# A change to a kernel

A Trainium2 kernel in raw Bass. Each change is traced through the code before it is run; then its result is given, and at the end why.

## The inputs

From the reference program:

~~~python
kernel_name = 'mk_gps_d2_gnn_r16_7a3985'
~~~

The reference program's inputs, by name, type and shape:

~~~text
x: float32 [3125, 256]
src: int32 [100000]
dst: int32 [100000]
edge_type_8: int32 [100000]
L0_gnn_W0: float32 [256, 256]
L0_gnn_b0: float32 [256]
L0_gnn_g0: float32 [256]
L0_gnn_beta0: float32 [256]
L0_gnn_W1: float32 [256, 256]
L0_gnn_b1: float32 [256]
L0_gnn_g1: float32 [256]
L0_gnn_beta1: float32 [256]
L0_mix_Wqkv: float32 [256, 768]
L0_mix_Wout: float32 [256, 256]
L0_mix_gamma: float32 [256]
L0_ffn_Wr: float32 [256, 8]
L0_ffn_br: float32 [8]
L0_ffn_ln_g: float32 [8, 256]
L0_ffn_ln_b: float32 [8, 256]
L0_ffn_W1: float32 [8, 256, 1024]
L0_ffn_b1: float32 [8, 1024]
L0_ffn_W2: float32 [8, 1024, 256]
L0_ffn_b2: float32 [8, 256]
L1_gnn_W: float32 [8, 256, 256]
L1_gnn_attn_src: float32 [8, 32]
L1_gnn_attn_dst: float32 [8, 32]
L1_mix_wq: float32 [256, 256]
L1_mix_wk: float32 [256, 256]
L1_mix_wv: float32 [256, 256]
L1_mix_wo: float32 [256, 256]
L1_mix_bo: float32 [256]
L1_mix_ln_k_g: float32 [64]
L1_mix_ln_k_b: float32 [64]
L1_mix_ln_v_g: float32 [64]
L1_mix_ln_v_b: float32 [64]
L1_ffn_router_w1: float32 [256, 128]
L1_ffn_router_b1: float32 [128]
L1_ffn_router_w2: float32 [128, 6]
L1_ffn_router_b2: float32 [6]
L1_ffn_expert_w1: float32 [6, 256, 256]
L1_ffn_expert_b1: float32 [6, 256]
L1_ffn_expert_w2: float32 [6, 256, 256]
L1_ffn_expert_b2: float32 [6, 256]
L1_ffn_expert_w3: float32 [6, 256, 256]
L1_ffn_expert_b3: float32 [6, 256]
~~~

## The kernel

This version passes the check below. Parts that the changes do not touch are left out, as marked.

~~~python
from contextlib import ExitStack, contextmanager
import numpy as np
import concourse.bass as bass
from concourse import mybir
F32 = mybir.dt.float32
BF16 = mybir.dt.bfloat16
I32 = mybir.dt.int32
I16 = mybir.dt.int16
ALU = mybir.AluOpType
ACT = mybir.ActivationFunctionType
AX = mybir.AxisListType.X
ds = bass.ds
P = 128
N, E, D = 3125, 100000, 256
KT = D // P
NT = -(-N // P)
NP = NT * P
# ... lines 18 to 20 left out
NC = NQ * QC
ROWS = 112
GRP = NC // ROWS
R = 8
# ... lines 25 to 28 left out
NW = NP // WIN
RUNS = 16
# ... lines 31 to 41 left out
DEEP = 4
RW = D + 1 + 8
# ... lines 44 to 49 left out
def tiles(eng, n, step):
    with eng.Fori(0, n // 2) as i:
        step(i * 2, 0)
        step(i * 2 + 1, 1)
    if n % 2:
        step(n - 1, 0)
def chain(eng, sem, base):
    count = [0]
    def link(ins):
        count[0] += 1
        ins.then_inc(sem, 1)
        eng.wait_ge(sem, base + count[0])
    return link
# ... lines 63 to 103 left out
    def sb(self, ctx, name, shape, dt=F32):
        return ctx.enter_context(self.nc.sbuf_tensor(name, shape, dt))[(slice(None),) * len(shape)]
    def ps(self, ctx, name, shape, dt=F32):
        return ctx.enter_context(self.nc.psum_tensor(name, shape, dt))[(slice(None),) * len(shape)]
def load_inputs(g, c, targets, keys):
    nc, io = g.nc, g.io
    with ExitStack() as ctx:
# ... lines 111 to 114 left out
        rows16 = g.sb(ctx, "rows_dst16", [P, GRP, P], I16)
        edge16 = g.sb(ctx, "ends_dst16", [1, 2], I16)
        keys16 = g.sb(ctx, "rows_key16", [P, GRP, P], I16)
        tail16 = g.sb(ctx, "tail_key16", [KSPAN, P], I16)
# ... lines 119 to 129 left out
        trips = g.sb(ctx, "span_trips", [1, NW], I32)
# ... lines 131 to 133 left out
        with nc.Block() as block:
# ... lines 135 to 165 left out
            def _(act):
                for dst, name in ((c.ident, "c_ident"), (c.nodes, "c_nodes"), (c.head32, "c_head32"),
# ... lines 168 to 194 left out
            def _(v):
                link = chain(v, dve, 0)
# ... lines 197 to 226 left out
                link(nc.vector.tensor_reduce(lo[:, :], rowsf["dst"][:, :, :], AX, ALU.min))
                for k, (w, m) in enumerate(c.windows):
                    nw = m.shape[2]
                    link(nc.vector.memset(m[:, :, :], 0.0))
                    for j in range(GRP):
                        with_in = c.scr[0:ROWS, 0, 0:nw]
                        other = c.scr[0:ROWS, 1, 0:nw]
                        link(nc.vector.tensor_scalar(with_in, c.winedge[0:ROWS, k, 0, 0:nw],
                                                     hi[0:ROWS, j:j + 1], None, ALU.is_le))
                        link(nc.vector.scalar_tensor_tensor(
                            out=other, in0=c.winedge[0:ROWS, k, 1, 0:nw], scalar=lo[0:ROWS, j:j + 1],
                            in1=with_in, op0=ALU.is_ge, op1=ALU.mult))
                        for a in range(2):
                            link(nc.vector.scalar_tensor_tensor(
                                out=m[0:ROWS, a, :], in0=other, scalar=step_of[0:ROWS, k, a, j:j + 1],
                                in1=m[0:ROWS, a, :], op0=ALU.mult, op1=ALU.max))
                    nc.vector.memset(c.scr[0:1, 2, 0:1], 0.0).then_inc(ranged, 1)
                for k, (w, m) in enumerate(c.windows[0:2]):
                    nw = m.shape[2]
                    v.wait_ge(pool, k + 1)
                    b = c.bounds[k]
                    f = c.scr[0:1, 0:4, 0:nw]
                    n = (NQ, NPAIR)[k]
                    link(nc.vector.tensor_scalar(f[:, 0, :], m[0:1, 0, :], -1.0, float(n), ALU.mult, ALU.add))
                    link(nc.vector.tensor_scalar(f[:, 0, :], f[:, 0, :], float(n - 2), None, ALU.min))
                    link(nc.vector.scalar_tensor_tensor(out=f[:, 1, :], in0=f[:, 0, :], scalar=2.0,
                                                        in1=m[0:1, 1, :], op0=ALU.add, op1=ALU.max))
                    link(nc.vector.tensor_tensor(f[:, 2, :], f[:, 1, :], f[:, 0, :], ALU.subtract))
                    link(nc.vector.tensor_tensor_scan(out=f[:, 3, :], data0=c.ones[0:1, 0:nw],
                                                      data1=f[:, 2, :], initial=0.0,
                                                      op0=ALU.mult, op1=ALU.add))
                    link(nc.vector.tensor_copy(b[0:1, 0, :], f[:, 0, :]))
                    link(nc.vector.tensor_copy(b[0:1, 1, :], f[:, 1, :]))
                    link(nc.vector.tensor_tensor(f[:, 2, :], f[:, 3, :], f[:, 1, :], ALU.subtract))
                    link(nc.vector.tensor_copy(b[0:1, 2, :], f[:, 2, :]))
                    link(nc.vector.tensor_copy(b[0:1, 3, :], f[:, 3, :]))
                    link(nc.vector.tensor_scalar(f[:, 2, HALF:nw], f[:, 2, HALF:nw], f[:, 3, HALF - 1:HALF],
                                                 None, ALU.subtract))
                    link(nc.vector.tensor_copy(b[0:1, 4, :], f[:, 2, :]))
                for n, ((w, m), (span, streams, b)) in enumerate(zip(c.windows[2:], c.spans)):
                    nw = m.shape[2]
                    v.wait_ge(pool, n + 3)
                    f = c.scr[0:1, 0:4, 0:nw]
                    link(nc.vector.tensor_scalar(f[:, 0, :], m[0:1, 0, :], -1.0, float(NC), ALU.mult, ALU.add))
                    link(nc.vector.tensor_scalar(f[:, 0, :], f[:, 0, :], float(NC - 1), None, ALU.min))
                    link(nc.vector.scalar_tensor_tensor(out=f[:, 1, :], in0=f[:, 0, :], scalar=1.0,
                                                        in1=m[0:1, 1, :], op0=ALU.add, op1=ALU.max))
                    link(nc.vector.tensor_copy(b[0:1, 0, :], f[:, 0, :]))
                    link(nc.vector.tensor_tensor(f[:, 1, :], f[:, 1, :], f[:, 0, :], ALU.subtract))
                    link(nc.vector.tensor_scalar(f[:, 2, :], f[:, 1, :], 1.0 / span, 0.4, ALU.mult, ALU.add))
                    link(nc.vector.tensor_copy(trips[:, 0:nw], f[:, 2, :]))
                    link(nc.vector.tensor_copy(f[:, 2, :], trips[:, 0:nw]))
                    link(nc.vector.scalar_tensor_tensor(out=f[:, 3, :], in0=f[:, 2, :], scalar=float(span),
                                                        in1=f[:, 1, :], op0=ALU.mult, op1=ALU.is_lt))
                    link(nc.vector.tensor_tensor(f[:, 2, :], f[:, 2, :], f[:, 3, :], ALU.add))
                    if b is c.spans[2][2]:
                        link(nc.vector.tensor_reduce(c.scr[0:1, 1, 0:nw // DEEP],
                                                     f[:, 2, :].rearrange("p (q k) -> p q k", k=DEEP), AX, ALU.max))
                        nw = nw // DEEP
                        link(nc.vector.tensor_copy(c.scr[0:1, 2, 0:nw], c.scr[0:1, 1, 0:nw]))
                        f = c.scr[0:1, 0:4, 0:nw]
                        b = b[:, :, 0:nw]
                    link(nc.vector.tensor_copy(b[0:1, 1, :], f[:, 2, :]))
                    for k in range(streams):
                        link(nc.vector.tensor_tensor_scan(out=f[:, 3, k::streams], data0=c.ones[0:1, 0:nw // streams],
                                                          data1=f[:, 2, k::streams], initial=0.0,
                                                          op0=ALU.mult, op1=ALU.add))
                    link(nc.vector.tensor_tensor(f[:, 2, :], f[:, 3, :], f[:, 2, :], ALU.subtract))
                    link(nc.vector.tensor_scalar(f[:, 2, :], f[:, 2, :], 1.0, None, ALU.add))
                    link(nc.vector.tensor_copy(b[0:1, 2, :], f[:, 2, :]))
                v.wait_ge(loaded, 16 * 10)
def count_of(eng, at):
    return eng.value_load(at) & 0xFFFFF
def load_bounds(eng, b, w, n=NQ, counted=2):
    first = eng.value_load(b[0:1, 0, ds(w, 1)], min_val=0, max_val=n - 2)
# ... lines 302 to 314 stand in the diff
    firsts = [eng.value_load(b[0:1, 0, ds(q * DEEP + k, 1)]).with_bounds(min_val=0, max_val=NC - 1)
              for k in range(DEEP)] if starts else []
    trips = eng.value_load(b[0:1, 1, ds(q, 1)]).with_bounds(min_val=1, max_val=most)
    off = count_of(eng, b[0:1, 2, ds(q, 1)]).with_bounds(min_val=1, max_val=NW // DEEP * most)
    return firsts, trips, off
def load_steps(eng, b, n=NQ):
    return eng.value_load(b[0:1, 3, b.shape[2] - 1:b.shape[2]], min_val=2 * b.shape[2],
                          max_val=n * b.shape[2])
def count_edges(g, c, counts, cleared, staged):
    nc = g.nc
    with ExitStack() as ctx:
        hi = g.sb(ctx, "source_hi", [P, NC])
        lo = g.sb(ctx, "source_lo", [P, NC + SPAN])
        key = g.sb(ctx, "row_key", [P, NC + SPAN])
        oh_key = g.sb(ctx, "onehot_key", [P, 2, SPAN, P], BF16)
        oh_lo = g.sb(ctx, "onehot_lo", [P, 2, SPAN, LO], BF16)
        zero = g.sb(ctx, "zero_columns", [P, MMN], BF16)
        out = g.sb(ctx, "counts_out", [P, 2, 2, HALF_LO])
        blank = g.sb(ctx, "blank_rows", [P, PU, D])
        acc = g.ps(ctx, "counts_acc", [P, 2, 2, MMN])
        cleared_s, blank_s = g.sem("rows_cleared"), g.sem("blank_ready")
        link_s = g.sem("count_chain")
        onehots, used = ([g.sem(f"count_onehots_{s}{k}") for k in range(2)] for s in ("ready", "used"))
        summed, evac = g.sem("count_window_summed"), g.sem("count_window_read")
        zeroed = g.sem("count_zeros_ready")
        stored = [g.sem(f"counts_stored{k}") for k in range(2)]
        with nc.Block() as block:
            @block.gpsimd
            def _(pl):
                nc.gpsimd.memset(blank, 0.0).then_inc(blank_s, 1)
                pl.wait_ge(blank_s, 1)
                for t in cleared:
                    n = t.shape[0] // UNIT
                    with pl.Fori(0, n) as i:
                        pl.dma_start(t[ds(i * UNIT, UNIT), :].rearrange("(k p) d -> p k d", p=P),
                                     blank).then_inc(cleared_s, 16)
                for j in range(MSPAN):
                    pl.dma_start(staged[:, NC + j, :], blank.rearrange("p a d -> p (a d)")[:, 0:RW]).then_inc(cleared_s, 16)
                pl.wait_ge(cleared_s, 16 * (sum(t.shape[0] // UNIT for t in cleared) + MSPAN))
            @block.vector
            def _(v):
                link = chain(v, link_s, 0)
                nc.vector.memset(zero, 0.0).then_inc(zeroed, 1)
                nc.vector.memset(lo[:, NC:NC + SPAN], -1.0).then_inc(zeroed, 1)
                nc.vector.memset(key[:, NC:NC + SPAN], -1.0).then_inc(zeroed, 1)
                link(nc.vector.tensor_scalar(hi, c.src, float(LO), None, ALU.is_ge))
                for k in range(2, HI):
                    link(nc.vector.scalar_tensor_tensor(out=hi, in0=c.src, scalar=float(k * LO), in1=hi,
                                                        op0=ALU.is_ge, op1=ALU.add))
                link(nc.vector.scalar_tensor_tensor(out=lo[:, 0:NC], in0=hi, scalar=-float(LO), in1=c.src,
                                                    op0=ALU.mult, op1=ALU.add))
                link(nc.vector.scalar_tensor_tensor(out=key[:, 0:NC], in0=c.dst[:, 0:NC], scalar=float(HI), in1=hi,
                                                    op0=ALU.mult, op1=ALU.add))
                v.wait_ge(zeroed, 3)
                for s in used:
                    v.sem_inc(s, 1)
                def build(w, k, at, seen):
                    v.wait_ge(used[k], seen)
                    for j in range(SPAN):
                        nc.vector.tensor_scalar(oh_key[:, k, j, :], c.row_keys[:, ds(w * P, P)], key[:, ds(at + j, 1)],
                                                None, ALU.is_equal)
                        ins = nc.vector.tensor_scalar(oh_lo[:, k, j, :], c.nodes[:, 0:LO], lo[:, ds(at + j, 1)],
                                                      None, ALU.is_equal)
                    ins.then_inc(onehots[k], 1)
                def window(w, k):
                    first, trips, off = load_spans(v, c.spans[0], w)
                    with v.Fori(0, trips) as i:
                        build(w, k, (first + i * SPAN).with_bounds(min_val=0, max_val=NC - 1), off + i)
                tiles(v, NCW, window)
            @block.tensor
            def _(pe):
                pe.wait_ge(zeroed, 3)
                def add(k, seen):
                    pe.wait_ge(onehots[k], seen)
                    for j in range(SPAN):
# ... lines 390 to 394 left out
                def window(w, k):
                    first, trips, off = load_spans(pe, c.spans[0], w)
# ... lines 397 to 400 left out
                    with pe.Fori(0, trips) as i:
                        add(k, off + i)
# ... lines 403 to 406 left out
                tiles(pe, NCW, window)
            @block.scalar
            def _(act):
# ... lines 410 to 416 left out
                tiles(act, NCW, window)
            @block.sync
            def _(sp):
# ... lines 420 to 423 left out
                tiles(sp, NCW, window)
                for s in stored:
                    sp.wait_ge(s, 16 * (NCW // 2) + 16)
def statistics(g, name, src, mean, rstd):
    nc = g.nc
    with ExitStack() as ctx:
        st = g.sb(ctx, f"{name}_stats", [P, NT, 6])
        t = g.sb(ctx, f"{name}_tmp", [P, 3, NT])
        loop, link_s, var_s, root_s = (g.sem(f"{name}_{x}") for x in ("stats", "chain", "var", "root"))
        with nc.Block() as block:
            @block.vector
            def _(v):
                with v.Fori(0, NT) as i:
# ... lines 437 to 439 left out
                link = chain(v, link_s, 0)
# ... lines 441 to 451 left out
                nc.vector.reciprocal(rstd, t[:, 0, :]).then_inc(link_s, 1)
# ... lines 453 to 456 left out
def normalize(g, name, c, src, dst, gain=None, shift=None, silu=False, add_to=None):
    nc = g.nc
    with ExitStack() as ctx:
# ... lines 460 to 464 left out
        link_s, ready, done = (g.sem(f"{name}_{x}") for x in ("nchain", "affine", "silu"))
# ... lines 466 to 469 left out
        with nc.Block() as block:
            @block.vector
            def _(v):
                def step(i, b):
                    link = chain(v, link_s, i * links)
# ... lines 475 to 493 left out
                tiles(v, NT, step)
            if silu:
                @block.scalar
                def _(act):
# ... lines 498 to 505 left out
                    tiles(act, NT, step)
            if add_to is not None:
                @block.gpsimd
                def _(pl):
# ... lines 510 to 515 left out
                    tiles(pl, NT, step)
def aggregate(g, name, c, counts, xn, wt, bias, h):
    nc = g.nc
    with ExitStack() as ctx:
# ... lines 520 to 527 left out
        agg, staged, turned, copied, projected, written, link_s = (
            g.sem(f"{name}_{x}") for x in ("agg", "stg", "trn", "cpy", "prj", "wrt", "chn"))
        with nc.Block() as block:
            @block.sync
            def _(sp):
# ... lines 533 to 537 left out
                tiles(sp, NT, step)
            @block.tensor
            def _(pe):
# ... lines 541 to 563 left out
                with pe.Fori(0, NT // 2) as i:
# ... lines 565 to 570 left out
            def _(v):
                v.sem_inc(staged, 2)
                v.sem_inc(written, 2)
                def mean(t, b):
                    link = chain(v, link_s, t * 2)
# ... lines 576 to 587 left out
                with v.Fori(0, NT // 2) as i:
# ... lines 589 to 594 left out
            def _(act):
# ... lines 596 to 600 left out
                tiles(act, NT, step)
# ... lines 602 to 705 left out
def route(g, name, c, logits, ne, gates, softmax_of_top):
    nc = g.nc
    with ExitStack() as ctx:
# ... lines 709 to 717 left out
        with nc.Block() as block:
            @block.vector
            def _(v):
                link = chain(v, vch, 0)
# ... lines 722 to 735 left out
                link(nc.vector.tensor_tensor(same[:, :, :, :], other, own, ALU.is_equal))
# ... lines 737 to 750 left out
def token_slots(g, name, gates, ne, total_rows, slots, shares, ranges):
# ... lines 752 to 754 left out
    with ExitStack() as ctx:
# ... lines 756 to 766 left out
        loaded, filled, masked, summed, link_s = (
            g.sem(f"{name}_{s}") for s in ("loaded", "filled", "masked", "summed", "chain"))
        sh = [P, NT, ne]
        with nc.Block() as block:
# ... lines 771 to 787 left out
            def _(v):
                link = chain(v, link_s, 0)
# ... lines 790 to 819 left out
                for k in range(2):
                    link(nc.vector.tensor_copy(slots[:, k, :], sf[:, k, :, :].rearrange("p t o -> p (t o)")))
                    link(nc.vector.tensor_tensor(inc, a, sf[:, k, :, :].to_broadcast(sh), ALU.is_equal))
# ... lines 823 to 827 left out
class WideWeights:
# ... lines 829 to 834 left out
    def fetch(self, eng, e, b):
        w1, w2, b1 = self.dram
        eng.dma_start(self.w1[:, b, :, :], w1[ds(e, 1), :, :].rearrange("a (k p) n -> p (a k) n", p=P)
                      ).then_inc(self.loaded[b], 16)
        eng.dma_start(self.w2[:, b, :, :], w2[ds(e, 1), :, :].rearrange("a (k p) n -> p (a k) n", p=P)
                      ).then_inc(self.loaded[b], 16)
        eng.dma_start(self.b1[:, b, :], b1[ds(e, 1), :, :].rearrange("a p m -> p (a m)")
# ... lines 842 to 882 left out
def experts_wide(g, name, c, rows_in, rows_out, ranges, ne, weights, b2, hid, ln):
# ... lines 884 to 886 left out
    with ExitStack() as ctx:
# ... lines 888 to 895 left out
        py = g.ps(ctx, f"{name}_py", [P, PU, MMN])
# ... lines 897 to 899 left out
        def bounds(eng, e):
            return (eng.value_load(ranges[0:1, 0, ds(e, 1)], min_val=0, max_val=rows_out.shape[0] // UNIT - 1),
                    eng.value_load(ranges[0:1, 1, ds(e, 1)], min_val=1, max_val=rows_out.shape[0] // UNIT))
        def units(eng, e, body):
            first, end = bounds(eng, e)
            with eng.Fori(first, end) as u:
                body(u)
        with nc.Block() as block:
# ... lines 908 to 911 left out
            def _(sp):
# ... lines 913 to 917 left out
                total = sp.value_load(ranges[0:1, 1, ne - 1:ne], min_val=ne, max_val=rows_out.shape[0] // UNIT)
                with sp.Fori(0, total) as u:
# ... lines 920 to 926 left out
            def _(pe):
# ... lines 928 to 939 left out
                with pe.Fori(0, ne // 2) as i:
# ... lines 941 to 963 left out
            def _(v):
                with v.Fori(0, ne // 2) as i:
# ... lines 966 to 977 left out
            def _(act):
# ... lines 979 to 995 left out
                with act.Fori(0, last) as i:
# ... lines 997 to 1003 left out
def experts_deep(g, name, c, xT, x, gates, ne, w1, w2, w3, b1, b2, b3):
# ... lines 1005 to 1008 left out
    with ExitStack() as ctx:
# ... lines 1010 to 1017 left out
        py = g.ps(ctx, f"{name}_py", [P, 4, MMN])
# ... lines 1019 to 1023 left out
        def expert(eng, first, second, last, e, wb):
            first(e, 0, wb, MMN)
            def at(s, b, w, following):
                second(e, s, b, w)
                if following:
                    first(e, s + 1, 1 - b, following)
                last(e, s, b, w)
            with eng.Fori(0, looped) as i:
# ... lines 1032 to 1037 left out
        with nc.Block() as block:
            @block.sync
            def _(sp):
                sp.dma_start(b3s, b3.rearrange("(a e) d -> a e d", a=1).to_broadcast([P, ne, D])
                             ).then_inc(bias_in, 16)
                with sp.Fori(0, ne // 2) as i:
# ... lines 1044 to 1053 left out
            def _(pe):
# ... lines 1055 to 1062 left out
                with pe.Fori(0, ne // 2) as i:
                    for wb in range(2):
                        def first(e, s, b, w, wb=wb):
# ... lines 1066 to 1080 left out
                        expert(pe, first, second, last, i * 2 + wb, wb)
            @block.scalar
            def _(act):
                act.sem_inc(relu1, free_b)
                act.sem_inc(relu2, free_b)
                def first(e, s, b, w, wb):
# ... lines 1087 to 1095 left out
                with act.Fori(0, ne // 2) as i:
                    for wb in range(2):
                        act.wait_ge(wload[wb], (i + 1) * 80)
                        expert(act, lambda e, s, b, w: first(e, s, b, w, wb),
                               lambda e, s, b, w: second(e, s, b, w, wb), nothing, i * 2 + wb, wb)
            @block.vector
            def _(v):
# ... lines 1103 to 1118 left out
                with v.Fori(0, ne // 2) as i:
# ... lines 1120 to 1160 left out
def linear_context(g, name, c, xT, wqkv, neg_row, q, wout, m_out):
    nc = g.nc
    with ExitStack() as ctx:
# ... lines 1164 to 1175 left out
        with nc.Block() as block:
            @block.gpsimd
            def _(pl):
# ... lines 1179 to 1182 left out
                tiles(pl, NT, step)
            @block.tensor
            def _(pe):
# ... lines 1186 to 1202 left out
                def context(t, b, first, last):
# ... lines 1204 to 1206 left out
                    for m in range(KT):
                        f = slice(m * P, (m + 1) * P)
                        nc.tensor.matmul(pc[:, m, 0:P], vv[0:n, b, f], ek[0:n, b, f], start=first, stop=last)
                        mm = nc.tensor.matmul(pc[:, 2 + m, 0:1], ek[0:n, b, f], ones[0:n, 0:1],
                                              start=first, stop=last)
# ... lines 1212 to 1216 left out
                with pe.Fori(0, NT // 2 - 1) as i:
# ... lines 1218 to 1230 left out
            def _(act):
# ... lines 1232 to 1237 left out
                tiles(act, NT, step)
            @block.vector
            def _(v):
# ... lines 1241 to 1245 left out
                tiles(v, NT, step)
# ... lines 1247 to 1256 left out
def head_softmax(g, name, q, scale):
    nc = g.nc
    nh = D // 32
    with ExitStack() as ctx:
        m = g.sb(ctx, f"{name}_m", [P, NT * nh, 1])
        link_s, shifted, exped = (g.sem(f"{name}_{s}") for s in ("chain", "shifted", "exped"))
        qh = q.rearrange("p t (h d) -> p (t h) d", d=32)
        mb = m.to_broadcast([P, NT * nh, 32])
        with nc.Block() as block:
            @block.vector
            def _(v):
                link = chain(v, link_s, 0)
# ... lines 1269 to 1279 left out
def head_norms(g, name, kv, gain, shift):
    nc = g.nc
    nh = 2 * D // 64
    with ExitStack() as ctx:
        st = g.sb(ctx, f"{name}_st", [P, NT * nh, 6])
        t = g.sb(ctx, f"{name}_t", [P, 3, NT * nh])
        link_s, per_head, var, root = (g.sem(f"{name}_{s}") for s in ("chain", "stats", "var", "root"))
        kvh = kv.rearrange("p t (h d) -> p (t h) d", d=64)
        with g.block() as block:
            @block.vector
            def _(v):
# ... lines 1291 to 1294 left out
                link = chain(v, link_s, 0)
# ... lines 1296 to 1381 left out
def relation_tables(g, name, c, xn, wt, table, dst_rows):
# ... lines 1383 to 1385 left out
    with ExitStack() as ctx:
# ... lines 1387 to 1396 left out
        with nc.Block() as block:
            @block.gpsimd
            def _(pl):
# ... lines 1400 to 1402 left out
                tiles(pl, NT, step)
            @block.tensor
            def _(pe):
# ... lines 1406 to 1427 left out
                with pe.Fori(0, NT // 2) as i:
# ... lines 1429 to 1434 left out
            def _(act):
# ... lines 1436 to 1449 left out
                with act.Fori(0, NT // 2) as i:
# ... lines 1451 to 1456 left out
            def _(v):
# ... lines 1458 to 1469 left out
                tiles(v, NT, drain)
            @block.sync
            def _(sp):
                for s in stored:
                    sp.sem_inc(s, 32)
                def step(t, b):
                    sp.wait_ge(read_v, (t + 2) * (nb + 1 - half))
                    sp.dma_start(table[ds(t * P, P), :, :], out[:, b, :, :]).then_inc(stored[b], 16)
                    sp.dma_start(dst_rows[ds(t * P, P), :], near[:, b, :]).then_inc(stored[b], 16)
                tiles(sp, NT, step)
                sp.wait_ge(stored[0], 32 + 32 * (NT - NT // 2))
                sp.wait_ge(stored[1], 32 + 32 * (NT // 2))
def split_exactly(g, name, parts, src):
    nc = g.nc
    with ExitStack() as own:
        rest = g.sb(own, f"{name}_rest", list(src.shape))
        link_s = g.sem(f"{name}_chain")
        with nc.Block() as block:
            @block.vector
            def _(v):
                link = chain(v, link_s, 0)
# ... lines 1491 to 1495 left out
class TargetGather:
    def __init__(self, g, name, ctx, c, parts, cols):
        self.nc, self.c, self.parts, self.cols = g.nc, c, parts, cols
        self.oh = g.sb(ctx, f"{name}_oh", [P, QC, P], BF16)
# ... lines 1500 to 1504 left out
    def build(self, v, b, q, g0):
        v.wait_ge(self.turned, g0 + 1)
        for j in range(QC):
            ins = self.nc.vector.tensor_scalar(self.oh[:, j, :], self.c.nodes[:, ds(b * P, P)],
                                               self.c.dst[:, ds(q * QC + j, 1)], None, ALU.is_equal)
        ins.then_inc(self.onehot, 1)
    def turn(self, pe, g0):
        pe.wait_ge(self.onehot, g0 + 1)
        pe.wait_ge(self.copied, g0 + 1)
        for j in range(QC):
            mm = self.nc.tensor.transpose(self.pt[:, j * P:(j + 1) * P], self.oh[:, j, :], self.c.ident16)
# ... lines 1516 to 1526 left out
    def tensor_block(self, pe, b, first, end, off):
        self.turn(pe, first + off)
        with pe.Fori(first + 1, end) as q:
            self.multiply(pe, b, q + off)
            self.turn(pe, q + off)
        self.multiply(pe, b, end + off)
    def scalar_steps(self, act):
        act.sem_inc(self.copied, 1)
        steps = load_steps(act, self.c.bounds[0])
        with act.Fori(0, steps) as s:
# ... lines 1537 to 1540 left out
def gather_sources(g, name, ctx, c, block, table, staged, raw):
    nc = g.nc
    rows_of = table.rearrange("n r d -> (n r) d")
# ... lines 1544 to 1579 left out
def score_edges(g, name, c, keys, near, src_ready, scores):
    nc = g.nc
    wide = KSPAN * P
    with ExitStack() as ctx:
        key = g.sb(ctx, f"{name}_key", [P, DEEP, wide], I16)
        ids = g.sb(ctx, f"{name}_ids", [P, NW])
        oh = g.sb(ctx, f"{name}_oh", [P, DEEP, wide], BF16)
# ... lines 1587 to 1593 left out
        with g.block() as block:
            @block.scalar
            def _(act):
                act.dma_start(ids, g.io["c_key_ids"]).then_inc(ids_in, 16)
                with act.Fori(0, NW // DEEP) as q:
                    firsts, trips, off = load_locked(act, c.spans[2], q)
                    with act.Fori(0, trips) as u:
                        for k in range(DEEP):
                            at = (firsts[k] + u * KSPAN).with_bounds(min_val=0, max_val=NC - 1)
                            act.wait_ge(onehot, (off + u) * DEEP + k + 1)
# ... lines 1604 to 1606 left out
            def _(pe):
                with pe.Fori(0, NW // DEEP) as q:
                    trips, off = load_locked(pe, c.spans[2], q, starts=False)[1:]
                    with pe.Fori(0, trips) as u:
                        pe.wait_ge(taken, off + u)
                        for k in range(DEEP):
                            pe.wait_ge(onehot, (off + u) * DEEP + DEEP + k + 1)
                            for j in range(KSPAN):
                                at = (k * KSPAN + j) * 3 * HD
                                mm = nc.tensor.matmul(pg[:, at:at + 3 * HD], oh[:, k, j * P:(j + 1) * P],
# ... lines 1617 to 1620 left out
            def _(v):
# ... lines 1622 to 1627 left out
                with v.Fori(0, NW // DEEP) as q:
                    firsts, trips, off = load_locked(v, c.spans[2], q)
                    with v.Fori(0, trips) as u:
                        n = (off + u) * DEEP
                        for k in range(DEEP):
                            v.wait_ge(landed[k], (off + u) * 16)
                            nc.vector.tensor_scalar(oh[:, k, :], key[:, k, :], ids[:, ds(q * DEEP + k, 1)], None,
                                                    ALU.is_equal).then_inc(onehot, 1)
                        v.wait_ge(rows, off + u)
# ... lines 1637 to 1639 left out
                        v.wait_ge(taken, off + u + 1)
                        for k in range(DEEP):
                            at = (firsts[k] + u * KSPAN).with_bounds(min_val=0, max_val=NC - 1)
# ... lines 1643 to 1659 left out
def run_maxima(g, name, c, scores, targets, out):
# ... lines 1661 to 1666 left out
    with ExitStack() as ctx:
        t = g.sb(ctx, f"{name}_targets", [P, length + 2], I16)
# ... lines 1669 to 1674 left out
        first = g.sb(ctx, f"{name}_first", [P, 1])
# ... lines 1676 to 1679 left out
        staged, turned, spread, link_s, ends_in, row_out, into_in, col_out, scanned, back_st, back_t, back = (
            g.sem(f"{name}_{x}") for x in ("staged", "turned", "spread", "chain", "ends", "row", "into",
# ... lines 1682 to 1684 left out
        def loads(eng, k):
            for r in range(k, RUNS, 2):
                eng.dma_start(t[r * HD:(r + 1) * HD, :],
                              targets[r * length:(r + 1) * length + 2].rearrange("(a n) -> a n", a=1)
                              .to_broadcast([HD, length + 2])).then_inc(loaded[k], 16)
        with nc.Block() as block:
# ... lines 1691 to 1694 left out
            def _(pl):
# ... lines 1696 to 1699 left out
                tiles(pl, ns, stage)
# ... lines 1701 to 1706 left out
                tiles(pl, ns, unstage)
            @block.tensor
            def _(pe):
                pe.sem_inc(turned, 2)
                pe.sem_inc(back_t, 2)
                def flip(ready, read, done):
# ... lines 1713 to 1718 left out
                    tiles(pe, ns, step)
# ... lines 1720 to 1732 left out
            def _(act):
# ... lines 1734 to 1738 left out
                tiles(act, ns, step)
            @block.vector
            def _(v):
                v.sem_inc(back, 2)
                link = chain(v, link_s, 0)
# ... lines 1744 to 1750 left out
                link(nc.vector.tensor_reduce(first[0:1, :], pe_row[0:1, 0:P], AX, ALU.max))
                link(nc.vector.tensor_copy(c.unsorted, first[0:1, :]))
# ... lines 1753 to 1755 left out
                for k in range(2):
# ... lines 1757 to 1767 left out
                    for h in range(HD):
                        if k == 0:
                            frm, to = slice(0, RUNS - 1), slice(1, RUNS)
                        else:
                            frm, to = slice(RUNS - 1, 0, -1), slice(RUNS - 2, None, -1)
                        ins = nc.vector.tensor_tensor_scan(out=into[:, to, h], data0=row[:, 1, frm, h],
# ... lines 1774 to 1777 left out
                    link(nc.vector.tensor_copy(first, pe_col[:, 0:1]))
                    scan = nc.vector.tensor_tensor_scan(out=seq, data0=gap, data1=seq, initial=first[:, 0:1],
# ... lines 1780 to 1789 left out
                tiles(v, ns, keep)
def if_unsorted(eng, c):
    return eng.If(eng.value_load(c.unsorted, min_val=0, max_val=1) > 0)
def window_maxima(g, name, c, scores, flat, out):
    nc = g.nc
    half = NW // 2
    with ExitStack() as ctx:
# ... lines 1797 to 1805 left out
        with nc.Block() as block:
# ... lines 1807 to 1810 left out
            def _(v):
                def spread(w, q, j, g0):
                    v.wait_ge(turned, g0 * PAIR + j + 1)
                    nc.vector.scalar_tensor_tensor(
                        out=won[:, j, :, :],
                        in0=c.nodes[:, ds(w * WIN, WIN)].rearrange("p (n o) -> p n o", o=1).to_broadcast([P, WIN, HD]),
                        scalar=c.dst[:, ds(q * PAIR + j, 1)],
                        in1=scores[:, ds(q * PAIR + j, 1), :].to_broadcast([P, WIN, HD]),
                        op0=ALU.is_equal, op1=ALU.mult).then_inc(won_s, 1)
# ... lines 1820 to 1828 left out
                with if_unsorted(v, c):
# ... lines 1830 to 1833 left out
                    with v.Fori(0, NW) as w:
# ... lines 1835 to 1838 left out
                        with v.Fori(wf + 1, we) as p:
# ... lines 1840 to 1844 left out
                        reduce(1, we + wo - 1)
                        combine(w, we + wo)
                    steps = load_steps(v, c.bounds[1], NPAIR)
                    v.wait_ge(combined, steps + 1)
                    nc.vector.tensor_copy(red[:, 0:1], red[:, 1:2]).then_inc(final, 1)
                    v.wait_ge(moved, 1)
                    for k in range(2):
                        ins = nc.vector.tensor_copy(rows[:, k, :], pr[0:half, k, 0:P])
                    ins.then_inc(final, 1)
            @block.tensor
            def _(pe):
                with if_unsorted(pe, c):
                    pe.sem_inc(turned, PAIR)
                    steps = load_steps(pe, c.bounds[1], NPAIR)
                    with pe.Fori(0, steps) as p:
                        for j in range(PAIR):
                            pe.wait_ge(won_s, p * PAIR + j + 1)
                            pe.wait_ge(reduced, p * PAIR + j + 1)
                            nc.tensor.transpose(pt[:, j, 0:P], won[:, j, :, :].rearrange("p n h -> p (n h)"),
                                                c.ident).then_inc(turned, 1)
                    pe.wait_ge(final, 1)
                    for k in range(2):
                        mm = nc.tensor.transpose(pr[0:half, k, 0:P], mx[:, k * half:(k + 1) * half], c.ident)
                    mm.then_inc(moved, 1)
            @block.sync
            def _(sp):
                sp.wait_ge(loaded, 1)
                with if_unsorted(sp, c):
                    sp.wait_ge(final, 2)
                    sp.dma_start(flat.rearrange("(k w) n -> w k n", k=2), rows).then_inc(stored, 16)
                    sp.wait_ge(stored, 16)
                    sp.dma_start(out, flat.rearrange("w (n h) -> (w n) h", h=HD).rearrange("(t p) h -> p t h", p=P)
                                 ).then_inc(loaded, 16)
                    sp.wait_ge(loaded, 17)
def greatest_by_target(g, name, c, parts, out):
    nc = g.nc
    with ExitStack() as ctx:
        tg = TargetGather(g, name, ctx, c, parts, HD)
        pgj = tg.pg[:, 0:QC * HD].rearrange("p (j n) -> p j n", j=QC)
        with nc.Block() as block:
            @block.vector
            def _(v):
                with if_unsorted(v, c):
                    nc.vector.memset(out, 0.0).then_inc(tg.taken, 1)
                    v.wait_ge(tg.taken, 1)
                    def take(q, g1):
                        v.wait_ge(tg.rows, g1 + 1)
                        v.wait_ge(tg.taken, g1)
                        o = out[:, ds(q * QC, QC), :]
                        nc.vector.tensor_tensor(o, o, pgj, ALU.add).then_inc(tg.taken, 1)
                    with v.Fori(0, NT) as b:
                        first, end, off = load_bounds(v, c.bounds[0], b)
                        tg.build(v, b, first, first + off)
                        with v.Fori(first + 1, end) as q:
                            tg.build(v, b, q, q + off)
                            take(q - 1, q + off)
                        take(end - 1, end + off)
            @block.tensor
            def _(pe):
                with if_unsorted(pe, c):
                    pe.sem_inc(tg.turned, 1)
                    pe.sem_inc(tg.rows, 1)
                    with pe.Fori(0, NT) as b:
                        first, end, off = load_bounds(pe, c.bounds[0], b)
                        tg.tensor_block(pe, b, first, end, off)
            @block.scalar
            def _(act):
                with if_unsorted(act, c):
                    tg.scalar_steps(act)
def weighted_messages(g, name, c, staged, scores, greatest, x):
    nc = g.nc
    parts = [(j, min(j + MPART, MSPAN)) for j in range(0, MSPAN - MPART + 1, MPART)]
    parts[-1] = (parts[-1][0], MSPAN)
    np_ = len(parts)
    with ExitStack() as ctx:
# ... lines 1920 to 1926 stand in the diff
        res = g.sb(ctx, f"{name}_res", [P, 2, D])
        acc = g.ps(ctx, f"{name}_acc", [P, 2, MMN])
        landed = [g.sem(f"{name}_landed{q}") for q in range(np_)]
        weighed, shares, used, summed, out_s, link_s, ready = (
            g.sem(f"{name}_{s}") for s in ("weighed", "shares", "used", "summed", "out", "chain", "ready"))
        with nc.Block() as block:
            @block.sync
            def _(sp):
                with sp.Fori(0, NT) as b:
                    first, trips, off = load_spans(sp, c.spans[1], b)
                    with sp.Fori(0, trips) as i:
                        at = (first + i * MSPAN).with_bounds(min_val=0, max_val=NC - 1)
                        for q, (lo, hi) in enumerate(parts):
                            sp.wait_ge(weighed, (off + i) * np_ + q + 1)
                            sp.dma_start(row[:, lo:hi, :], staged[:, ds(at + lo, hi - lo), :]).then_inc(landed[q], 16)
            @block.scalar
            def _(act):
                act.sem_inc(shares, np_)
                act.wait_ge(ready, 3)
                with act.Fori(0, NT) as b:
                    first, trips, off = load_spans(act, c.spans[1], b)
                    with act.Fori(0, trips) as i:
                        at = (first + i * MSPAN).with_bounds(min_val=0, max_val=NC - 1)
                        for q, (lo, hi) in enumerate(parts):
                            act.wait_ge(used, (off + i) * np_ + q + 1)
                            nc.scalar.activation(msg[:, lo:hi, D:D + HD], scores[:, ds(at + lo, hi - lo), :], ACT.Exp)
                            nc.scalar.copy(to[:, lo:hi], c.dst[:, ds(at + lo, hi - lo)]).then_inc(shares, 1)
            @block.vector
            def _(v):
                v.sem_inc(weighed, 2 * np_)
                nc.vector.memset(zero, 0.0).then_inc(ready, 1)
# ... lines 1958 to 1968 stand in the diff
                            row[:, lo:hi, 0:D].rearrange("p c (h d) -> p c h d", h=HD),
# ... lines 1970 to 1977 stand in the diff
                    link(nc.vector.tensor_tensor(
                        res[:, k, :].rearrange("p (h d) -> p h d", h=HD),
                        acc[:, k, 0:D].rearrange("p (h d) -> p h d", h=HD),
                        den[:, k, 1, :].rearrange("p (h o) -> p h o", o=1).to_broadcast([P, HD, D // HD]),
                        ALU.mult))
# ... lines 1983 to 2002 stand in the diff
                    nc.tensor.matmul(acc[:, k, P:2 * P], zero, zero, start=False, stop=False,
                                     skip_group_check=True)
                    nc.tensor.matmul(acc[:, k, 2 * P:2 * P + HD], zero, zero[:, 0:HD], start=False,
                                     stop=False, skip_group_check=True)
                    with pe.Fori(0, trips) as i:
                        for q, (lo, hi) in enumerate(parts):
                            pe.wait_ge(weighed, (off + i) * np_ + np_ + q + 1)
                            for j in range(lo, hi):
                                mm = nc.tensor.matmul(acc[:, k, 0:D + HD], oh[:, j, :], msg[:, j, :], start=False,
                                                      stop=False, skip_group_check=True)
                            mm.then_inc(used, 1)
                    nc.tensor.matmul(acc[:, k, 0:HD], zero, zero[:, 0:HD], start=False, stop=True,
                                     skip_group_check=True).then_inc(summed, 1)
                tiles(pe, NT, block_of)
def add_into(g, name, x, y):
    done = g.sem(f"{name}_done")
    with g.block() as block:
        @block.vector
        def _(v):
            g.nc.vector.tensor_tensor(x, x, y, ALU.add).then_inc(done, 1)
            v.wait_ge(done, 1)
def load(g, name, pairs):
    with g.nc.Block() as block:
        sems = [g.sem(f"{name}_load{k}") for k in range(2)]
        @block.sync
        def _(sp):
            for dst, src in pairs[0::2]:
                sp.dma_start(dst, src).then_inc(sems[0], 16)
            sp.wait_ge(sems[0], 16 * len(pairs[0::2]))
        @block.scalar
        def _(act):
            for dst, src in pairs[1::2]:
                act.dma_start(dst, src).then_inc(sems[1], 16)
            if pairs[1::2]:
                act.wait_ge(sems[1], 16 * len(pairs[1::2]))
def over_partitions(vec):
    return vec.rearrange("(a n) -> a n", a=1).to_broadcast([P, vec.shape[0]])
def by_rows(w):
    return w.rearrange("(k p) n -> p k n", p=P)
def build_program(nc, io, out):
    g, c = Program(nc, io), Names()
    targets = nc.dram_tensor("targets", (NC * P + 2,), I16, kind="Internal").ap()
    keys = nc.dram_tensor("target_keys", ((NC + KSPAN) * P,), I16, kind="Internal").ap()
    dst_rows = nc.dram_tensor("target_scores", (NP, R * HD), F32, kind="Internal").ap()
    counts = nc.dram_tensor("edge_counts", (NP, NP), F32, kind="Internal").ap()
    table = nc.dram_tensor("relation_rows", (NP, R, RW), F32, kind="Internal").ap()
    staged = nc.dram_tensor("edge_rows", (P, NC + MSPAN, RW), F32, kind="Internal").ap()
    most_units = 2 * NP // UNIT + 8
    rows_in = nc.dram_tensor("expert_rows_in", ((most_units + 1) * UNIT, D), F32, kind="Internal").ap()
    rows_out = nc.dram_tensor("expert_rows_out", (most_units * UNIT, D), F32, kind="Internal").ap()
    max_rows = nc.dram_tensor("maxima_rows", (NP // WIN, WIN * HD), F32, kind="Internal").ap()
    with ExitStack() as ctx:
        c.x = g.sb(ctx, "x_residual", [P, NT, D])
        c.ident = g.sb(ctx, "ident", [P, P])
        c.ident16 = g.sb(ctx, "ident16", [P, P], BF16)
        c.nodes = g.sb(ctx, "node_ids", [P, NP], I16)
        c.head32 = g.sb(ctx, "head32", [P, P])
        c.head64 = g.sb(ctx, "head64", [P, P])
        c.earlier = g.sb(ctx, "earlier", [P, 8, 8])
        c.unsorted = g.sb(ctx, "unsorted", [1, 1], I32)
        c.relation_ids = g.sb(ctx, "relations", [P, R])
        c.src, c.typ = (g.sb(ctx, n, [P, NC]) for n in ("src_f", "type_f"))
        c.dst = g.sb(ctx, "dst_f", [P, NC + MSPAN])
        c.row = g.sb(ctx, "table_row", [P, NC], I32)
        c.bounds = [g.sb(ctx, "block_quads", [1, 5, NT], I32), g.sb(ctx, "window_quads", [1, 5, NW], I32)]
        c.spans = [(SPAN, 2, g.sb(ctx, "window_spans", [1, 3, NCW], I32)),
                   (MSPAN, 1, g.sb(ctx, "block_spans", [1, 3, NT], I32)),
                   (KSPAN, 1, g.sb(ctx, "key_spans", [1, 3, NW], I32))]
        c.xn = g.sb(ctx, "xn", [P, NT, D + 1])
        filled = g.sem("ones_filled")
        counting = ctx.enter_context(ExitStack())
        c.row_keys = g.sb(counting, "row_keys", [P, NCW * P], I16)
        with ExitStack() as own:
            c.ones = g.sb(own, "ones_row", [P, NW])
# ... lines 2077 to 2155 left out
        with ExitStack() as own:
            with ExitStack() as inner:
# ... lines 2158 to 2174 left out
                relation_tables(g, "tab", c, c.xn, wt, table, dst_rows)
# ... lines 2176 to 2184 left out
            with ExitStack() as inner:
# ... lines 2186 to 2197 left out
                with g.sharing() as block:
                    src_ready = gather_sources(g, "srcs", inner, c, block, table, staged, scores)
# ... lines 2200 to 2307 left out
~~~

## The check

Each version is built for the chip and then run in the instruction-level simulator with its race detector on. The run must end, and the outputs must be finite and agree with the reference within bounds. A version can fail by a data race, a semaphore race, a deadlock, NaN or inf, wrong values, a read of memory that it has not written, or a refusal by the build. The simulator fills memory that was never written with NaN and refuses most reads of bytes that still belong to an earlier tile.

## Change 1, to the kernel above

~~~diff
--- before.py
+++ after.py
@@ -302,13 +302,14 @@
     end = eng.value_load(b[0:1, 1, ds(w, 1)], min_val=2, max_val=n)
     off = count_of(eng, b[0:1, counted, ds(w, 1)])
     return first, end, off
-def load_spans(eng, table, w):
+def load_spans(eng, table, w, starts=True):
     span, _, b = table
     most = -(-NC // span)
-    first = eng.value_load(b[0:1, 0, ds(w, 1)]).with_bounds(min_val=0, max_val=NC - 1)
+    if starts:
+        first = eng.value_load(b[0:1, 0, ds(w, 1)]).with_bounds(min_val=0, max_val=NC - 1)
     trips = eng.value_load(b[0:1, 1, ds(w, 1)]).with_bounds(min_val=1, max_val=most)
     off = count_of(eng, b[0:1, 2, ds(w, 1)]).with_bounds(min_val=1, max_val=b.shape[2] * most)
-    return first, trips, off
+    return (first, trips, off) if starts else (trips, off)
 def load_locked(eng, table, q, starts=True):
     span, _, b = table
     most = -(-NC // span)
@@ -1920,7 +1921,7 @@
         row = g.sb(ctx, f"{name}_row", [P, MSPAN, RW])
         msg = g.sb(ctx, f"{name}_msg", [P, MSPAN, D + HD])
         to = g.sb(ctx, f"{name}_to", [P, MSPAN])
-        mine = g.sb(ctx, f"{name}_mine", [P, P], I16)
+        mine = g.sb(ctx, f"{name}_mine", [P, 2, P], I16)
         oh = g.sb(ctx, f"{name}_oh", [P, MSPAN, P])
         zero = g.sb(ctx, f"{name}_zero", [P, P])
         den = g.sb(ctx, f"{name}_den", [P, 2, 2, HD])
@@ -1958,11 +1959,11 @@
                 nc.vector.memset(scores[:, NC:NC + MSPAN, :], 0.0).then_inc(ready, 1)
                 real = scores[:, 0:NC, :]
                 nc.vector.tensor_tensor(real, real, greatest, ALU.subtract).then_inc(ready, 1)
-                def visit(n):
+                def visit(n, k):
                     for q, (lo, hi) in enumerate(parts):
                         v.wait_ge(shares, n * np_ + q + 1)
                         for j in range(lo, hi):
-                            nc.vector.tensor_scalar(oh[:, j, :], mine, to[:, j:j + 1], None, ALU.is_equal)
+                            nc.vector.tensor_scalar(oh[:, j, :], mine[:, k, :], to[:, j:j + 1], None, ALU.is_equal)
                         v.wait_ge(landed[q], n * 16)
                         nc.vector.tensor_tensor(
                             msg[:, lo:hi, 0:D].rearrange("p c (h d) -> p c h d", h=HD),
@@ -1970,8 +1971,14 @@
                             msg[:, lo:hi, D:D + HD].rearrange("p c (h o) -> p c h o", o=1)
                             .to_broadcast([P, hi - lo, HD, D // HD]),
                             ALU.mult).then_inc(weighed, 1)
-                def result(b, k):
-                    link = chain(v, link_s, b * 4 + 1)
+                def visits(b, k, made):
+                    trips, off = load_spans(v, c.spans[1], b, starts=False)
+                    nc.vector.tensor_copy(mine[:, k, :], c.nodes[:, ds(b * P, P)]).then_inc(link_s, 1)
+                    with v.Fori(0, trips) as i:
+                        v.wait_ge(link_s, made)
+                        visit(off + i, k)
+                def result(b, k, base):
+                    link = chain(v, link_s, base)
                     v.wait_ge(summed, b + 1)
                     link(nc.vector.tensor_scalar(den[:, k, 0, :], acc[:, k, D:D + HD], 1e-12, None, ALU.add))
                     link(nc.vector.reciprocal(den[:, k, 1, :], den[:, k, 0, :]))
@@ -1983,20 +1990,18 @@
                     nc.vector.tensor_tensor(tile_of(x, b), tile_of(x, b), res[:, k, :],
                                             ALU.add).then_inc(out_s, 1)
                 v.sem_inc(out_s, 2)
-                def block_of(b, k):
-                    first, trips, off = load_spans(v, c.spans[1], b)
-                    nc.vector.tensor_copy(mine, c.nodes[:, ds(b * P, P)]).then_inc(link_s, 1)
-                    with v.Fori(0, trips) as i:
-                        v.wait_ge(link_s, b * 4 + 1)
-                        visit(off + i)
-                    result(b, k)
-                tiles(v, NT, block_of)
+                visits(0, 0, 1)
+                with v.Fori(0, NT // 2) as i:
+                    for k in range(2):
+                        visits(i * 2 + k + 1, 1 - k, i * 8 + 4 * k + 2)
+                        result(i * 2 + k, k, i * 8 + 4 * k + 2)
+                result(NT - 1, 0, (NT - 1) * 4 + 1)
             @block.tensor
             def _(pe):
                 pe.sem_inc(used, 2 * np_)
                 pe.wait_ge(ready, 1)
                 def block_of(b, k):
-                    first, trips, off = load_spans(pe, c.spans[1], b)
+                    trips, off = load_spans(pe, c.spans[1], b, starts=False)
                     pe.wait_ge(out_s, b + 1)
                     nc.tensor.matmul(acc[:, k, 0:P], zero, zero, start=True, stop=False,
                                      skip_group_check=True)
~~~

### Trace

1. The diff, hunk by hunk.
 - `load_spans` gains `starts=True`. With `starts=False` it skips the load of `b[0:1, 0, ...]` and returns `(trips, off)`.
 - `mine` goes from `[P, P]` to `[P, 2, P]` I16.
 - `visit(n, k)` reads `mine[:, k, :]`.
 - New `visits(b, k, made)` holds the copy into `mine[:, k, :]` (increments `link_s`) and the trip loop. `result` takes `base`.
 - The vector driver becomes `visits(0, 0, 1)`, a loop of `visits(b+1)` then `result(b)`, and a final `result(NT - 1, 0, ...)`.
 - The tensor engine's `block_of` takes two values from `load_spans`.

2. `load_spans`. When `starts` is false, `first` is never bound, and the conditional return does not evaluate it. The two new callers unpack two values. The vector and tensor callers in `count_edges`, and the sync and scalar callers in `weighted_messages`, pass no flag and unpack three. `first` was unused by the tensor engine and by the old vector `block_of`, so no address loses its source. This closes.

3. Space and operands. `mine` grows from 256 to 512 bytes per partition. That growth is small and the total cannot be formed from the printed lines. `mine[:, k, :]` is 128 unit-step I16 elements in SBUF starting at partition 0, with the row length and dtype of the old operand. The scalar `to[:, j:j + 1]` also starts at partition 0, so the different-quadrant rule does not arise.

4. Block coverage. N = 3125 and P = 128 give NT = 25, so `v.Fori(0, NT // 2)` has i = 0..11.
 - Before the loop: visits 0 in slot 0.
 - i=0: visits(1, 1), result(0, 0), visits(2, 0), result(1, 1).
 - i=6: visits(13, 1), result(12, 0), visits(14, 0), result(13, 1).
 - i=11: visits(23, 1), result(22, 0), visits(24, 0), result(23, 1).
 - After the loop: result(24, 0).
 Every block is visited once and finished once. The largest index, 24, fits the 25 columns of `block_spans`, and `c.nodes[:, ds(24 * P, P)]` ends at 3200 = NP. The slot is block parity, the same as the `k` that `tiles(pe, NT, block_of)` gives for `acc`, with block 24 on k=0.

5. Do the `link_s` constants match the increments? Each block makes one copy increment and three `link` calls: the add, the reciprocal and the multiply into `res`. The add into `x` increments `out_s` instead.
 - visits(0): the copy brings `link_s` to 1, and made = 1.
 - b=0: copy of block 1 gives 2, made = 2; result base 2, waits 3, 4, 5.
 - b=1 (i=0, k=1): copy gives 6, made = 0+4+2 = 6; waits 7, 8, 9.
 - b=12 (i=6, k=0): the value before is 4*12+1 = 49; copy gives 50, made = 48+2 = 50; waits 51..53.
 - b=23 (i=11, k=1): before 93; copy gives 94, made = 88+4+2 = 94; waits 95..97.
 - Final: base 24*4+1 = 97; waits 98..100.
 Could one of these be met by a later increment? Only the vector engine increments `link_s`. The copy is waited for inside a loop whose trip count has lower bound 1, and each `link` waits before the next instruction. Each threshold is therefore the exact current total.

6. Is `mine` written before its reads and not overwritten too soon? `v.wait_ge(link_s, made)` heads every trip, before the `tensor_scalar` reads of that slot, which covers the warning that the vector engine's DRAIN does not make a same-engine read-after-write safe. The copy for block b+1 replaces block b-1's ids. The last reads of those precede the `weighed` increments that the tensor engine waits for before `summed`. `result(b-1)`, which runs before this copy, does `v.wait_ge(summed, b)`. Reads of block b that may still be in flight use the other slot. Slot 1 is first written by visits(1, 1), before any read of it.

7. Can the vector engine stall in visits(b+1) because result(b) has not run? The tensor engine's block b+1 waits for `out_s` >= b+2. `v.sem_inc(out_s, 2)` plus b finished results gives b+2, and results 0..b-1 are issued before visits(b+1). For block 1 the threshold is 2, met by the initial increment alone. For block 24 it is 25 = 2 + 23 results, all issued by then except that result 22 is the twenty-third: results 0..22 precede visits(24, 0), so it is met.

8. Does the single-buffered `msg`/`oh` path still move? For visit n, the scalar engine needs `used` >= n*np_+q+1. The initial value is 2*np_, and n starts at 1, so the first visit goes at once and visit n needs part q of visit n-1. The first visit of block b+1 needs only block b's matmuls, which wait on `weighed` and on no result of b. A second visit of block b+1 needs the tensor engine inside block b+1, allowed by step 7. The sync engine's row reload waits for `weighed` at n*np_+q+1 with the same initial 2*np_, again one visit behind. `landed[q]` reaches n*16 with one load per visit. No cycle appears.

9. Does the tensor engine overwrite sums before result(b) reads them? It may now finish all of block b+1 first, but that writes `acc[:, 1 - k, ...]`. Block b+2, which returns to slot k, waits for `out_s` >= b+3, meaning results 0..b have completed. `out_s` rises on the add into `x`, issued after the chained waits that complete both reads of `acc`. The value of MMN is in left-out lines, so bank separation cannot be computed. However, the old waits already let block b+1's opening `start=True` matmul run while result(b) read `acc`, with the same `out_s` thresholds, so the permitted pair of slots is unchanged.

10. `v.wait_ge(summed, b + 1)` may now find b+2 already present. Only the tensor engine increments it, and matmuls complete in program order according to the Trainium skill's TensorE page, so b+1 still means block b is complete. `den` and `res` slot k are rewritten at result(b+2). That follows `summed` >= b+3, which follows the tensor engine's wait for result b's add. Their last readers have finished.

11. Block end. The last add into `x` has no later wait on the vector engine, but its increment and position at the end of the block are those of the old form. The integer arguments of visits(0, 0, 1) and result(24, 0, 97) suit the same `ds` and `wait_ge` calls, since `tiles` already passed the integer 24.

12. Weighing. No fault was followed to a failure. The riskiest new access is the copy into `mine[:, 1 - k, :]` ahead of result(b). It is closed by the second slot and by the `summed` wait in result(b-1). The riskiest wait, the tensor engine's `out_s` at block b+1, is met by b earlier results plus the initial 2. The remaining doubt is the unseen space total and bank width. The forecast is a pass.

Verdict before the run: it passes the check (chance of passing: 91 in 100).

### Result

The version passed the check. It also gave the right result on a Trainium2 chip.

## Why change 1 passed

A near version failed with a data race:

~~~text
RaceCondition: Single-core race (core 0)
READ(msg_den) without proper synchronization with prior op WRITE(msg_den) which is DVE instruction #5348, but this READ is only synchronized with DVE instructions through #5346.
Prior Instruction I-11782 : DVE TensorScalarPtr wait:S[msg_summed]>=25 out=[dt.float32@msg_den_set:[[32, 128], [1, 8]]] in=[dt.float32@msg_acc_set+256:[[1024, 128], [1, 8]], 0.000000000001] op0=AluOpType.add reverse0=False op1=AluOpType.bypass reverse1=False apply_transpose=False is_tensor_scalar_addr=False is_scalar_tensor_tensor=False is_tensor_tensor_scan=False negate_second_output=False  update:S[msg_chain]++1
[cut]
~~~

From that version to this one:

~~~diff
--- before.py
+++ after.py
@@ -1996,5 +1996,5 @@
                         visits(i * 2 + k + 1, 1 - k, i * 8 + 4 * k + 2)
                         result(i * 2 + k, k, i * 8 + 4 * k + 2)
-                result(NT - 1, 0, (NT - 1) * 4 + 1 - 3)
+                result(NT - 1, 0, (NT - 1) * 4 + 1)
             @block.tensor
             def _(pe):
~~~

The easiest place to break is the count on `link_s`. Each copy into `mine` now runs ahead of the previous block's `result`, so a result's base depends on whether one more copy has already been counted.

Inside the loop, block 23 starts its chain after 25 copies and 23 results of three links: 25 + 69 = 94, which is `i * 8 + 4 * k + 2` at i=11, k=1. Its waits end at 97. No further copy comes between that and the final result, so its base is the 97 already reached, `(NT - 1) * 4 + 1`, and its waits are 98, 99 and 100.

The near version subtracts 3 there. Its base is 94 and its waits are 95, 96 and 97, all met before the first link runs. The message's prior write is the add into `msg_den` with `S[msg_summed]>=25`, which is block 24, slot 0. The cut hides the reader's line, but the only instruction that reads `den[:, k, 0, :]` is `reciprocal(den[:, k, 1, :], den[:, k, 0, :])`.

The deciding rule, from the message and from the Trainium skill's VectorE page, is that queue order does not make a same-engine read-after-write safe. In a chain like this one, where the wait alone stands between the writer and its reader, that wait must need the writer's own increment. The near version on a chip: not run.

The trace in hindsight. The forecast was right. Step 5 decided it: it recounted the final base as 97 with waits 98..100, the count the near version gets wrong. Step 12 ranked the copy into `mine` and the `out_s` wait as riskiest, while the near run's fault lay in the `link_s` base that step 5 had closed. Step 9 left bank width open because MMN is in left-out lines. The message prints a partition step of 1024 fp32 for `msg_acc`, so with shape `[P, 2, MMN]` MMN is 512, or 2 KiB per slot. The pass settles the space doubt.

To carry over. When a loop is software-pipelined over one chained semaphore, recount the base of the peeled last step separately, because it lacks the increment that runs ahead inside the loop; a base that is too low makes its waits pass early.
